# A change to a kernel

A Trainium2 kernel in raw Bass. Each change is traced through the code before it is run; then its result is given, and at the end why.

## The inputs

From the reference program:

~~~python
kernel_name = 'mk_conv_seq_d2_conv_nchw512_3912d8'
~~~

The reference program's inputs, by name, type and shape:

~~~text
x: float32 [8, 512, 32, 32]
L0_conv_Wq: float32 [512, 512]
L0_conv_bq: float32 [512]
L0_conv_Wk: float32 [512, 512]
L0_conv_bk: float32 [512]
L0_conv_Wv: float32 [512, 512]
L0_conv_bv: float32 [512]
L0_conv_Wo: float32 [512, 512]
L0_conv_bo: float32 [512]
L0_conv_Wsp: float32 [8, 512]
L0_conv_bsp: float32 [8]
L0_conv_Wse1: float32 [32, 512]
L0_conv_bse1: float32 [32]
L0_conv_Wse2: float32 [512, 32]
L0_conv_bse2: float32 [512]
L0_conv_gamma: float32 [512]
L0_conv_beta: float32 [512]
L1_conv_PE: float32 [32, 32, 32]
L1_conv_Wq: float32 [256, 512]
L1_conv_bq: float32 [256]
L1_conv_Wk: float32 [256, 512]
L1_conv_bk: float32 [256]
L1_conv_Wv: float32 [512, 512]
L1_conv_bv: float32 [512]
L1_conv_W1: float32 [512, 512]
L1_conv_b1: float32 [512]
L1_conv_W2: float32 [512, 512]
L1_conv_b2: float32 [512]
~~~

## The kernel

This version passes the check below. Parts that the changes do not touch are left out, as marked.

~~~python
from contextlib import ExitStack
import concourse.bass as bass
from concourse import mybir
F32 = mybir.dt.float32
F32R = mybir.dt.float32r
ALU = mybir.AluOpType
ACT = mybir.ActivationFunctionType
AX_X = mybir.AxisListType.X
P = 128
B, C, H, W = 8, 512, 32, 32
N = H * W
HALF = 512
NH = N // HALF
CC = C // P
HEADS = 8
PAIRS = HEADS // 2
D = C // HEADS
NT = N // P
TILES = 2 * NT
GT = TILES // NH
SE = C // 16
# ... lines 22 to 30 left out
FIRST = 0
# ... lines 32 to 39 left out
def layer0(nc, x, w_qkv, w_out, vec, w_sp, b_sp, w_se1, b_se1, w_se2, ident_d, mask_d, y):
    with ExitStack() as ctx:
# ... lines 42 to 45 left out
        def sem(name):
            return ctx.enter_context(nc.semaphore(name))
# ... lines 48 to 51 left out
        vecs = sb("vecs0", [P, len(V0) * CC])
        eps = sb("eps", [P, 1])
        bias = sb("bias", [P, 2])
        wsp = sb("wsp", [P, CC, HEADS])
        bsp = sb("bsp", [HEADS, 2])
        wse1 = sb("wse1", [P, CC, SE])
# ... lines 58 to 62 left out
        xf = sb("xf", [P, CC, N])
# ... lines 64 to 77 left out
        full = sb("full", [P, HALF])
        high = [sb(f"qk_high{o}", [P, N], F32R) for o in range(2)]
        low = [sb(f"qk_low{o}", [P, N], F32R) for o in range(2)]
        q1 = [sb(f"q1_{j}", [P, N], F32R) for j in range(2)]
        k1 = [sb(f"k1_{j}", [P, N], F32R) for j in range(2)]
        qk2 = sb("qk2", [D + 4, 2, 2, N], F32R)
        q2, k2 = ([qk2[:, o, j, :] for j in range(2)] for o in range(2))
        vt = sb("vt0", [P, NT, P])
        prob = sb("prob", [P, 2, N])
        pt = sb("pt", [P, 2, NT, HALF])
        nmax = sb("nmax0", [P, TILES])
        zsum = sb("zsum0", [P, TILES])
        zinv = sb("zinv0", [P, TILES])
        zdiag = sb("zdiag", [P, 2, HALF])
        zrow = sb("zrow", [P, HALF])
        ps_s = [ps(f"ps_s{i}", [P, N]) for i in range(2)]
# ... lines 94 to 101 stand in the diff
        x_in = sem("x_in")
        wqk_in, wv_in = sem("wqk_in"), sem("wv_in")
        mask_out = sem("mask_out")
        mask_in = sem("mask_in")
        q_in, k_in = sem("q_in"), sem("k_in")
        y_out = sem("y_out")
        sp_ps = sem("sp_ps")
        sp_e = sem("sp_e")
        mask_ok = sem("mask_ok")
        pool_ok = sem("pool_ok")
        se1_ps, hid_ok, se2_ps, sez_ok, see_ok = (sem(n) for n in ("se1_ps", "hid_ok", "se2_ps", "sez_ok", "see_ok"))
        cw_ok = sem("cw_ok")
        xf_ok = sem("xf_ok")
        qk_ps = sem("qk_ps")
        full_ok = sem("full_ok")
# ... lines 117 to 120 left out
        v_ok = sem("v_ok")
# ... lines 122 to 129 left out
        zrow_ok = sem("zrow_ok")
# ... lines 131 to 145 left out
        def vec_at(name, c):
            return vecs[:, V0[name] + c:V0[name] + c + 1]
        def halves(t, g):
            return t[:, g * HALF:(g + 1) * HALF]
        QK_AT = {i: [] for i in range(TILES)}
        for n in range(4 * CC):
            QK_AT[1 + n // 2 if n < 4 else n - 1 if n != 8 else n].append((n // CC, n % CC))
        ENDS = {i: n for i in range(TILES) for n, c in QK_AT[i] if c == CC - 1}
        SP_AT = (1, 2)
        POOL_AT = range(CC)
        SQUEEZE_AT, EXCITE_AT, GATE_AT = 10, 11, 12
        PARTS = NH * CC
        PART_AT = (3, 4, 5, 8, 9, 10, 11, 12)
        PSUM_QK = (1, 1, 0, 0)
# ... lines 160 to 168 stand in the diff
                    sp.dma_start(wqk[:], w_qkv[pair, :, :, 0:2 * P].rearrange("o p c n -> (o p) c n")).then_inc(wqk_in, 16)
                def load_v(pair):
                    sp.dma_start(wv[:], w_qkv[pair, :, :, 2 * P:].rearrange("o p c n -> (o p) c n")).then_inc(wv_in, 16)
                load_qk(slice(0, 1))
                load_v(slice(0, 1))
                sp.dma_start(ident[:], ident_d).then_inc(ident_in, 16)
                sp.dma_start(wo[:], w_out).then_inc(wo_in, 16)
                sp.wait_ge(const_ok, 1)
                def gates(k, nxt):
                    sp.wait_ge(mask_ok, k + 1)
                    sp.dma_start(mask_d[:, 1:4, :], mrow[:]).then_inc(mask_out, 16)
                    sp.dma_start(mask_d[:, 0:1, :], mrow[:, 0:1, :]).then_inc(mask_out, 16)
# ... lines 181 to 187 stand in the diff
                        sp.wait_ge(s_ps, k * TILES)
                    sp.wait_ge(low_ok, k * 4 + 2)
                    for j in range(2):
                        own = slice(D * j, D * j + D)
# ... lines 192 to 197 stand in the diff
                    sp.wait_ge(low_ok, k * 4 + 4)
                    for j in range(2):
                        own = slice(D * j, D * j + D)
                        sp.dma_start(k1[j][0:D, :].bitcast(F32), high[1][own, :].bitcast(F32)).then_inc(k_in, 16)
# ... lines 202 to 216 stand in the diff
                                     yt[:, c, :]).then_inc(y_out, 16)
                sp.wait_ge(y_out, B * CC * 16 + 1)
                sp.wait_ge(x_in, (B + 1 + CC) * 16)
                sp.wait_ge(wqk_in, (B * PAIRS + 2) * 16)
                sp.wait_ge(wv_in, (B * PAIRS + 1) * 16)
                sp.wait_ge(mask_in, (B * PAIRS + 1) * MASK_COPIES)
                sp.wait_ge(q_in, (B * PAIRS + 1) * COPIES)
                sp.wait_ge(k_in, (B * PAIRS + 1) * COPIES)
            @block.tensor
            def _(pe):
                def spatial(k, g):
                    if g:
# ... lines 229 to 239 stand in the diff
                def squeeze(k):
                    pe.wait_ge(pool_ok, (k + 1) * CC)
                    for c in range(CC):
                        mm = pe.matmul(ps_o[0:SE, 0:1], wse1[:, c, :], pooled[:, c:c + 1],
                                       start=c == 0, stop=c == CC - 1)
                    mm.then_inc(se1_ps, 1)
                def excite(k):
                    pe.wait_ge(hid_ok, k + 1)
                    for c in range(CC):
                        mm = pe.matmul(ps_o[:, 1 + c:2 + c], wse2[:, c * P:(c + 1) * P], hid[:],
                                       start=True, stop=True)
                    mm.then_inc(se2_ps, 1)
                def quarter(k, n, c, dst):
                    if n == 0 and c == 0:
                        pe.wait_ge(wqk_in, (k + 1) * 16)
                    mm = pe.matmul(dst, wqk[:, c, n // NH * P:(n // NH + 1) * P], halves(xf[:, c, :], n % NH),
                                   start=c == 0, stop=c == CC - 1)
                    if c == CC - 1:
                        mm.then_inc(qk_ps, 1)
                def queries_keys(k, n):
                    for c in range(CC):
                        quarter(k, n, c, halves(ps_s[PSUM_QK[n]], n % NH))
# ... lines 262 to 274 stand in the diff
                        j, t = i % 2, i // 2
                        if i >= 2:
                            pe.wait_ge(exp_ok, it * TILES + i - 1)
                        for g in range(NH):
                            pe.matmul(halves(ps_s[j], g), q1[j][:, t * P:(t + 1) * P], halves(k1[j], g),
                                      start=True, stop=False)
                            mm = pe.matmul(halves(ps_s[j], g), q2[j][:, t * P:(t + 1) * P], halves(k2[j], g),
                                           start=False, stop=True)
                        mm.then_inc(s_ps, 1)
                    def turn(i):
                        pe.wait_ge(exp_ok, it * TILES + i + 1)
                        for h, copied in ((0, pt_a), (1, pt_d)):
                            if i:
                                pe.wait_ge(copied, it * TILES + i)
# ... lines 289 to 292 left out
                    def weigh(g):
                        end = GT * g + GT - 1
                        pe.wait_ge(pt_a, it * TILES + end + 1)
                        pe.wait_ge(pt_d, it * TILES + end + 1)
                        if g:
                            pe.wait_ge(at_ok, it * NH + g)
                            if last:
                                pe.wait_ge(sez_ok, b + 2)
                        else:
                            pe.wait_ge(v_ok, it * 2 + 2)
                        for m in range(NT):
                            for j in range(2):
                                own = slice(D * j, D * j + D)
                                pe.matmul(ps_o[own, :], vt[:, m, own], pt[:, j, m, :],
                                          start=m == 0, stop=m == NT - 1)
                        pe.wait_ge(diag_ok, it * TILES + end + 1)
                        if last:
                            pe.wait_ge(part_ok, b * PARTS + (PARTS if g else 3))
                        else:
                            pe.wait_ge(full_ok, (it + 1) * 4 + 2 * g + 2)
                        for j in range(2):
                            mm = pe.matmul(ps_p[D * j:D * j + D, :], ones[:], zdiag[:, j, :], start=True, stop=True)
                        mm.then_inc(o_ps, 1)
                    def part(n):
                        if n == 0:
                            pe.wait_ge(wo_in, 16)
                            pe.wait_ge(at_ok, it * NH)
                            pe.wait_ge(sp_e, b * 2 + 4)
                        elif PART_AT[n - 1] < GT <= PART_AT[n]:
                            pe.wait_ge(zrow_ok, it * NH + 2)
                        else:
                            pe.wait_ge(part_ok, b * PARTS + n)
                        for c in range(CC - 1):
                            mm = pe.matmul(ps_p[:], wo[:, c, n // NH * P:(n // NH + 1) * P],
# ... lines 327 to 335 stand in the diff
                                part(PART_AT.index(i))
                            if i == SQUEEZE_AT:
                                pe.wait_ge(at_ok, it * NH + 1)
                                squeeze(b + 1)
                            if i == EXCITE_AT:
                                excite(b + 1)
                        else:
                            for n, c in QK_AT[i]:
                                if c == 0 and n == 0:
                                    pe.wait_ge(v_ok, it * 2 + 2)
                                elif c == 0 and n == 2:
                                    pe.wait_ge(zrow_ok, it * NH + 2)
# ... lines 348 to 359 stand in the diff
                        turn(i)
                        filler(i)
                        if i == GT - 1:
# ... lines 363 to 373 stand in the diff
                for n in range(4):
                    queries_keys(0, n)
                pe.wait_ge(ident_in, 16)
                with pe.Fori(0, B) as b:
                    with pe.Fori(0, PAIRS - 1) as p:
                        attend(pe.snap(b * PAIRS + p), False)
                    it = pe.snap(b * PAIRS + PAIRS - 1)
                    attend(it, True)
                    for g in range(NH):
                        if g:
                            pe.wait_ge(at_ok, (b + 1) * NH * PAIRS)
                        for o in range(CC - 1):
# ... lines 386 to 390 left out
                    for g in range(NH):
# ... lines 392 to 399 left out
                    for g in range(NH):
# ... lines 401 to 415 left out
            def _(act):
                def spatial(k, g):
                    act.wait_ge(sp_ps, k * 2 + g + 1)
                    act.activation(halves(gate, g), ps_p[0:HEADS, :], ACT.Exp, bias=bsp[:, 1:2],
# ... lines 420 to 427 left out
                def gated(k, c):
                    if c == 0:
                        act.wait_ge(cw_ok, k + 1)
                    if k is not FIRST:
                        act.wait_ge(part_ok, (k - 1) * PARTS + NH * (c + 1))
                    act.activation(xf[:, c, :], xraw[:, c, :], ACT.Identity, scale=cw[:, c:c + 1]).then_inc(xf_ok, 1)
                def biases(p):
                    act.activation(bias[:, 0:1], vecs[:, bass.ds(p + V0["bq"], 1)], ACT.Identity, scale=SCALE0)
                    act.activation(bias[:, 1:2], vecs[:, bass.ds(p + V0["bk"], 1)], ACT.Identity).then_inc(bias_ok, 1)
                def quarter(k, n, src):
                    if n == 0:
                        act.wait_ge(bias_ok, k + 1)
                    act.wait_ge(qk_ps, k * 4 + n + 1)
                    if n or k is not FIRST:
                        act.wait_ge(low_ok, k * 4 + n)
                    if n < NH:
                        ins = act.activation(full[:], src, ACT.Identity, bias=bias[:, 0:1], scale=SCALE0)
                    else:
                        ins = act.activation(full[:], src, ACT.Identity, bias=bias[:, 1:2])
                    ins.then_inc(full_ok, 1)
                def queries_keys(k, n):
                    quarter(k, n, halves(ps_s[PSUM_QK[n]], n % NH))
# ... lines 450 to 456 stand in the diff
                        if i >= 2:
                            act.wait_ge(t_ps, (it * TILES + i) * 2 - 2)
                        act.activation(prob[:, i % 2, :], ps_s[i % 2][:], ACT.Exp, bias=nmax[:, i:i + 1],
                                       accum_out=zsum[:, i:i + 1]).then_inc(exp_ok, 1)
                    def copy_t(i):
                        act.wait_ge(t_ps, (it * TILES + i) * 2 + 1)
                        q = i // 2 % 4
                        act.activation(pt[:, i % 2, 0:4, q * P:(q + 1) * P],
                                       ps_t[:, 0:HALF].rearrange("p (m n) -> p m n", m=4),
                                       ACT.Identity).then_inc(pt_a, 1)
                    def copy_z(g):
                        act.wait_ge(o_ps, it * NH + g + 2)
# ... lines 469 to 487 stand in the diff
                        elif last and i == SQUEEZE_AT:
                            squeeze(b + 1)
                        elif last and i == GATE_AT:
                            excite(b + 1)
# ... lines 492 to 498 stand in the diff
                squeeze(0)
                excite(0)
                act.sem_inc(y_out, 1)
                act.sem_inc(zrow_ok, 1)
                for c in range(CC):
                    gated(FIRST, c)
                biases(0)
                for n in range(4):
                    queries_keys(FIRST, n)
                with act.Fori(0, B) as b:
                    with act.Fori(0, PAIRS - 1) as p:
                        attend(act.snap(b * PAIRS + p), p, False)
                    it = act.snap(b * PAIRS + PAIRS - 1)
                    attend(it, None, True)
                    gated(b + 1, CC - 1)
                    for n in range(2):
                        queries_keys(it + 1, n)
                    for c in range(CC):
                        act.wait_ge(cen_ok, b * CC + c + 1)
                        act.activation(attn[:, c, :], yt[:, c, :], ACT.Square).then_inc(sq_ok, 1)
                        if c >= CC - 2:
                            queries_keys(it + 1, c)
                    act.wait_ge(var_ps, b + 1)
                    act.activation(std[:], ps_t[:, 0:NT], ACT.Sqrt, bias=eps[:]).then_inc(std_ok, 1)
                    act.wait_ge(rstd_ps, b + 1)
                    act.activation(total[:], ps_t[:], ACT.Identity).then_inc(rstd_ok, 1)
            @block.vector
# ... lines 526 to 539 stand in the diff
                    dve.tensor_tensor(sez[:], ps_o[:, 1:1 + CC], vecs[:, V0["bse2"]:V0["bse2"] + CC],
                                      ALU.add).then_inc(sez_ok, 1)
                    dve.wait_ge(see_ok, k + 1)
                    link(dve.tensor_scalar(sez[:], sez[:], 1.0, None, ALU.add), k)
                    dve.reciprocal(cw[:], sez[:]).then_inc(cw_ok, 1)
                def mask(k, steps):
                    for n in steps:
                        part = slice(n % 4 * N // 4, (n % 4 + 1) * N // 4)
                        if n < 4:
                            dve.wait_ge(sp_e, k * 2 + n // 2 + 1)
                            link(dve.tensor_scalar(gate[:, part], gate[:, part], 1.0, None, ALU.add), k)
                            last = dve.reciprocal(gate[:, part], gate[:, part])
                        elif n == 4:
# ... lines 553 to 560 left out
                        elif n == 5:
# ... lines 562 to 584 left out
                def split(k, n):
                    own = (n // NH, n % NH)
                    dve.wait_ge(full_ok, k * 4 + n + 1)
# ... lines 588 to 591 left out
                def part(b, n):
                    o, g = n // NH, n % NH
# ... lines 594 to 596 left out
                    dve.scalar_tensor_tensor(halves(yt[:, o, :], g), ps_p[:], vec_at("bo", o), halves(xf[:, o, :], g),
# ... lines 598 to 603 left out
                def attend(it, p, last):
                    def maxima(i):
                        dve.wait_ge(s_ps, it * TILES + i + 1)
                        dve.tensor_reduce(nmax[:, i:i + 1], ps_s[i % 2][:], AX_X, ALU.max,
                                          negate=True).then_inc(max_ok, 1)
                    def copy_t(i):
                        q = i // 2 % 4
                        dve.wait_ge(t_ps, (it * TILES + i) * 2 + 2)
                        dve.tensor_copy(pt[:, i % 2, 4:8, q * P:(q + 1) * P],
                                        ps_t[:, HALF:N].rearrange("p (m n) -> p m n", m=4)).then_inc(pt_d, 1)
                        dve.reciprocal(zinv[:, i:i + 1], zsum[:, i:i + 1]).then_inc(zinv_ok, 1)
                    def place(g):
                        dve.wait_ge(zrow_ok, it * NH + g + 2)
                        dst = attn[:, bass.ds(p, 1), g * HALF:(g + 1) * HALF].rearrange("p o n -> p (o n)")
                        dve.tensor_tensor(dst, ps_o[:], zrow[:], ALU.mult).then_inc(mul_ok, 1)
                        dve.wait_ge(mul_ok, it * NH + g + 1)
                        dve.tensor_scalar(dst, dst, vecs[:, bass.ds(p + V0["bv"], 1)], None,
# ... lines 621 to 623 left out
                    for i in range(TILES):
                        if i < TILES - 2:
                            maxima(i + 2)
                        copy_t(i)
                        if i == GT:
                            place(0)
                        if last and i in POOL_AT:
                            pool(b + 1, i)
                        if last and i == GATE_AT:
                            excite(b + 1)
                        if not last and i - 1 in ENDS:
                            split(it + 1, ENDS[i - 1])
                        if last and i in PART_AT:
                            part(b, PART_AT.index(i))
                        if last and i in MASK_AT:
                            mask(b + 1, MASK_AT[i])
                    place(1)
                dve.memset(mean_w[:], 1.0 / C)
                dve.memset(ones[:], 1.0)
# ... lines 643 to 649 stand in the diff
                excite(0)
                for steps, n in ((range(4), 0), ((4, 5), 1), ((6, 7, 8), 2), ((), 3)):
                    mask(0, steps)
                    split(0, n)
                with dve.Fori(0, B) as b:
                    with dve.Fori(0, PAIRS - 1) as p:
                        attend(dve.snap(b * PAIRS + p), p, False)
                    it = dve.snap(b * PAIRS + PAIRS - 1)
                    ch[0] = 0
                    attend(it, PAIRS - 1, True)
                    assert ch[0] == STEPS, ch[0]
                    for c in range(CC):
                        dve.wait_ge(wo_ps, b * CC + c + 1)
                        dve.wait_ge(part_ok, b * PARTS + NH * (c + 1))
# ... lines 664 to 668 left out
                        split(it + 1, n)
                    dve.wait_ge(mean_ps, b + 1)
                    for c in range(CC):
                        dve.tensor_tensor(yt[:, c, :], yt[:, c, :], ps_t[:], ALU.subtract).then_inc(cen_ok, 1)
                    split(it + 1, 2)
                    dve.wait_ge(sq_ok, b * CC + 2)
                    add_up(b * SUMS + CC - 1, attn, 1)
                    split(it + 1, 3)
                    for c in range(2, CC):
                        dve.wait_ge(sq_ok, b * CC + c + 1)
                        add_up(b * SUMS + CC - 1, attn, c)
                    dve.wait_ge(std_ok, b + 1)
                    dve.reciprocal(istd[:], std[:]).then_inc(istd_ok, 1)
# ... lines 682 to 688 stand in the diff
                        for i in range(TILES):
                            if i % GT == 0:
                                pool.wait_ge(o_ps, it * NH + i // GT + 1)
                            pool.wait_ge(zinv_ok, it * TILES + i + 1)
                            q = i // 2 % 4
                            pool.tensor_tensor(zdiag[:, i % 2, q * P:(q + 1) * P], ident[:],
                                               zinv[:, i:i + 1].broadcast_to([P, P]), ALU.mult).then_inc(diag_ok, 1)
                    for c in range(CC):
                        pool.wait_ge(sq_ok, b * CC + c + 1)
                        pool.tensor_tensor(yt[:, c, :], yt[:, c, :], vec_at("gamma", c).broadcast_to([P, N]),
                                           ALU.mult).then_inc(gamma_ok, 1)
                    pool.wait_ge(rstd_ok, b + 1)
                    for c in range(CC):
# ... lines 702 to 706 left out
def layer1(nc, y, w_qkv, w1_d, w2_d, vec, bv_d, pe_d, out):
    with ExitStack() as ctx:
# ... lines 709 to 712 left out
        def sem(name):
            return ctx.enter_context(nc.semaphore(name))
        w1 = sb("w1", [P, CC, C])
        w2 = sb("w2", [P, CC, C])
        vecs = sb("vecs1", [P, len(V1) * CC])
# ... lines 718 to 726 left out
        vt = [sb(f"vt1_{u}", [P, NT, P]) for u in range(2)]
# ... lines 728 to 734 left out
        nmax = sb("nmax1", [P, TILES])
        nms = sb("nms", [P, TILES])
        zsum = sb("zsum1", [P, TILES])
        zinv = sb("zinv1", [P, TILES])
        ps_s = [ps(f"ps1_s{i}", [P, N]) for i in range(2)]
        ps_o = ps("ps1_o", [P, N])
        ps_p = ps("ps1_p", [P, N])
        const_in = sem("const1_in")
        mlp_in = sem("mlp_in")
        x_in = sem("x1_in")
# ... lines 745 to 750 left out
        full_ok, high_ok, low_ok = sem("full1_ok"), sem("high1_ok"), sem("low1_ok")
        v_ok = sem("v1_ok")
# ... lines 753 to 759 left out
        at_ok = sem("at1_ok")
        part_ps = sem("part1_ps")
        part_ok = sem("part1_ok")
        h_ps = sem("h_ps")
        z01_ok, z23_ok, zc_ok, e_ok, num_ok, ln_ok, inv_ok = (
            sem(n) for n in ("z01_ok", "z23_ok", "zc_ok", "e_ok", "num_ok", "ln_ok", "inv1_ok"))
        mish_ok = sem("mish_ok")
        r_ps = sem("r_ps")
        res_ok = sem("res1_ok")
        zn_ok = sem("zn_ok")
        newton_ok = sem("newton_ok")
        MOVES = 16 * 16
# ... lines 772 to 778 stand in the diff
            @block.sync
            def _(sp):
                sp.dma_start(wpair[0][:], w_qkv[0]).then_inc(w_in[0], 16)
                sp.dma_start(xin[:], y[0]).then_inc(x_in, 16)
                for dst, src in ((vecs, vec), (pos, pe_d)):
                    sp.dma_start(dst[:], src).then_inc(const_in, 16)
                sp.dma_start(bv[:], bv_d.partition_broadcast(P)).then_inc(const_in, 16)
                sp.dma_start(wpair[1][:], w_qkv[1]).then_inc(w_in[1], 16)
                for dst, src in ((w1, w1_d), (w2, w2_d)):
                    sp.dma_start(dst[:], src).then_inc(mlp_in, 16)
                def operands(k, u):
                    for q_at, k_at, part, ready in (((0, 1), (0, 2), high, high_ok), ((2, 3), (1, 3), low, low_ok)):
                        sp.wait_ge(ready, k + 1)
                        for j in range(2):
                            for at in q_at:
                                sp.dma_start(qs[u][j][at * DQ:(at + 1) * DQ, :].bitcast(F32),
                                             part[DQ * j:DQ * j + DQ, :].bitcast(F32)).then_inc(op_in, 16)
                            for at in k_at:
                                sp.dma_start(ks[u][j][at * DQ:(at + 1) * DQ, :].bitcast(F32),
                                             part[QS1 + DQ * j:QS1 + DQ * j + DQ, :].bitcast(F32)).then_inc(op_in, 16)
# ... lines 799 to 801 left out
                operands(0, 0)
                sp.sem_inc(out_done, 1)
                with sp.Fori(0, B) as b:
                    nxt = sp.snap((b + 1) % B)
                    for u in range(PAIRS):
                        it = sp.snap(b * PAIRS + u)
                        weights(it, u)
                        if u == 0:
                            sp.wait_ge(out_done, b * CC * 16 + 1)
                            sp.dma_start(res[:], y[bass.ds(b, 1)].rearrange("o p c n -> (o p) c n")).then_inc(r_in, 16)
                        if u == PAIRS - 1:
                            sp.dma_start(xin[:], y[bass.ds(nxt, 1)].rearrange("o p c n -> (o p) c n")).then_inc(x_in, 16)
                        operands(it + 1, (u + 1) % 2)
                    for c in range(CC):
                        sp.wait_ge(res_ok, b * CC + c + 3)
                        sp.dma_start(out[bass.ds(b, 1), c * P:(c + 1) * P, :].rearrange("o p n -> (o p) n"),
                                     res[:, c, :]).then_inc(out_done, 16)
                sp.wait_ge(out_done, B * CC * 16 + 1)
                sp.wait_ge(x_in, (B + 1) * 16)
# ... lines 821 to 824 left out
            def _(pe):
                def chunk_product(dst, w, src, done):
                    for g in range(NH):
                        for c in range(CC):
                            mm = pe.matmul(halves(dst, g), w(c), halves(src(c), g), start=c == 0, stop=c == CC - 1)
                    mm.then_inc(done, 1)
                def qk_quarter(k, u, n):
                    g = n // 2
                    for c in range(2 * (n % 2), 2 * (n % 2) + 2):
                        mm = pe.matmul(halves(ps_p, g), wpair[u % 2][:, c, 0:P], halves(xin[:, c, :], g),
# ... lines 835 to 837 left out
                def v_tiles(k, u, tiles):
                    for m in tiles:
                        for c in range(CC):
                            mm = pe.matmul(ps_p[:, m * P:(m + 1) * P], xin[:, c, m * P:(m + 1) * P],
                                           wpair[u % 2][:, c, P:2 * P], start=c == 0, stop=c == CC - 1)
                    if m == NT - 1:
                        mm.then_inc(v_ps, 1)
                def scores(it, u, t, first_of=None):
                    for j in range(2):
                        if first_of is not None:
                            pe.wait_ge(res_ok, first_of * CC + j + 1)
                        pe.wait_ge(exp_ok, it * TILES + 2 * t + j + 1)
                        for g in range(NH):
                            mm = pe.matmul(halves(ps_s[j], g), ks[u % 2][j][:, t * P:(t + 1) * P],
                                           halves(qs[u % 2][j], g), start=True, stop=True)
                        mm.then_inc(s_ps, 1)
                def weigh(it, t):
# ... lines 855 to 857 left out
                    for g in range(NH):
# ... lines 859 to 862 left out
                pe.wait_ge(x_in, 16)
# ... lines 864 to 866 left out
                pe.wait_ge(full_ok, 1)
                v_tiles(0, 0, range(V_MLP))
                with pe.Fori(0, B) as b:
                    def part(it, n):
                        if n == 0:
                            pe.wait_ge(mlp_in, 2 * 16)
                            pe.wait_ge(v_ok, it + 1)
                        elif n >= 2:
                            pe.wait_ge(part_ok, b * PARTS + n - 1)
                        for c in range(CC - 1):
                            mm = pe.matmul(halves(ps_p, n % 2), w1[:, c, n // 2 * P:(n // 2 + 1) * P],
                                           halves(attn[:, c, :], n % 2), start=c == 0, stop=c == CC - 2)
                        mm.then_inc(part_ps, 1)
                    for u in range(PAIRS):
                        it = pe.snap(b * PAIRS + u)
                        k, last = it + 1, u == PAIRS - 1
                        if u == 0:
                            pe.wait_ge(op_in, (it + 1) * MOVES)
                            scores(it, u, 0, first_of=b)
                            v_tiles(it, 0, range(V_MLP, NT))
                        for t in range(NT):
                            if t < NT - 1:
                                scores(it, u, t + 1)
                            elif not last:
# ... lines 891 to 896 left out
                            if 0 <= n < 4:
                                if n == 0:
                                    pe.wait_ge(v_ok, it + 1)
                                    pe.wait_ge(w_in[(u + 1) % 2], (b * 2 + (u + 1) // 2 + 1) * 16)
                                    if last:
                                        pe.wait_ge(x_in, (b + 2) * 16)
                                        pe.wait_ge(part_ok, (b + 1) * PARTS)
                                qk_quarter(k, u + 1, n)
                            elif not last and t < V_STEP + len(V_TILES):
                                if t == V_STEP:
                                    pe.wait_ge(full_ok, it + 2)
                                v_tiles(k, u + 1, V_TILES[t - V_STEP])
                    pe.wait_ge(at_ok, (b + 1) * PAIRS + 1)
                    for o in range(2):
                        for g in range(NH):
                            mm = pe.matmul(halves(ps_s[o], g), w1[:, CC - 1, o * P:(o + 1) * P],
                                           halves(attn[:, CC - 1, :], g), start=True, stop=True)
                        mm.then_inc(h_ps, 1)
                    for o in range(2, CC):
                        pe.wait_ge(z01_ok, b * 2 + o - 1)
# ... lines 917 to 925 stand in the diff
                                pe.wait_ge(z23_ok, b * 2 + o + 1)
                            for g in range(NH):
                                mm = pe.matmul(halves(ps_s[o], g), w2[:, c, o * P:(o + 1) * P], halves(hid[:, c, :], g),
                                               start=c == 0, stop=c == CC - 1)
                            if c == CC - 1:
                                mm.then_inc(r_ps, 1)
                    for o in range(2, CC):
                        pe.wait_ge(res_ok, b * CC + o + 1)
                        chunk_product(ps_s[o % 2], lambda c: w2[:, c, o * P:(o + 1) * P],
                                      lambda c: hid[:, c, :], r_ps)
            @block.scalar
            def _(act):
                act.sem_inc(exp_ok, 2)
                act.sem_inc(at_ok, 1)
                act.wait_ge(const_in, 3 * 16)
                def exps(it, t):
                    for j in range(2):
                        i = 2 * t + j
                        act.wait_ge(nms_ok, it * TILES + i + 1)
                        act.wait_ge(o_ps, it * NT + t + 1)
                        act.activation(prob[:, t % 2, j, :], ps_s[j][:], ACT.Exp, bias=nms[:, i:i + 1],
                                       scale=SCALE1, accum_out=zsum[:, i:i + 1]).then_inc(exp_ok, 1)
                def qk_high(k):
                    act.wait_ge(full_ok, k + 1)
                    if k is not FIRST:
                        act.wait_ge(op_in, k * MOVES)
                    act.activation(high[:], full[:], ACT.Identity).then_inc(high_ok, 1)
                def part(b, n):
                    act.wait_ge(part_ps, b * PARTS + n + 1)
                    o = n // 2
                    act.activation(halves(hid[:, o, :], n % 2), halves(ps_p, n % 2), ACT.Identity,
                                   bias=vecs[:, V1["b1"] + o:V1["b1"] + o + 1]).then_inc(part_ok, 1)
                qk_high(FIRST)
                with act.Fori(0, B) as b:
                    exps(act.snap(b * PAIRS), 0)
                    for u in range(PAIRS):
                        it = act.snap(b * PAIRS + u)
# ... lines 963 to 973 left out
                    def hidden(c):
                        act.wait_ge(h_ps, b * CC + c + 1)
                        act.activation(hid[:, c, :], ps_s[c % 2][:], ACT.Identity,
                                       bias=vecs[:, V1["b1"] + c:V1["b1"] + c + 1]).then_inc(z23_ok, 1)
# ... lines 978 to 992 left out
            def _(dve):
# ... lines 994 to 996 left out
                dve.wait_ge(const_in, 3 * 16)
                def qk_full(k, u):
                    dve.wait_ge(qk_ps, k + 1)
                    dve.scalar_tensor_tensor(full[:], ps_p[:], vecs[:, V1["bqk"] + u:V1["bqk"] + u + 1],
                                             pos[:], ALU.add, ALU.add).then_inc(full_ok, 1)
# ... lines 1002 to 1004 left out
                def pair_values(k, u):
                    dve.wait_ge(v_ps, k + 1)
                    dve.tensor_tensor(vt[u % 2][:], ps_p[:].rearrange("p (m n) -> p m n", m=NT),
                                      bv[:, u * P:(u + 1) * P].rearrange("p (o n) -> p o n", o=1)
                                      .broadcast_to([P, NT, P]), ALU.add).then_inc(v_ok, 1)
                def maxima(it, t):
                    for j in range(2):
                        i = 2 * t + j
                        dve.wait_ge(s_ps, it * TILES + i + 1)
                        dve.tensor_reduce(nmax[:, i:i + 1], ps_s[j][:], AX_X, ALU.max,
                                          negate=True).then_inc(max_ok, 1)
                        dve.wait_ge(max_ok, it * TILES + i + 1)
                        dve.tensor_scalar(nms[:, i:i + 1], nmax[:, i:i + 1], SCALE1, None,
                                          ALU.mult).then_inc(nms_ok, 1)
                def scaled(it, u, t):
                    dve.wait_ge(exp_ok, it * TILES + 2 * t + 4)
# ... lines 1021 to 1023 left out
                    for j in range(2):
                        last = dve.tensor_scalar(vs[:, t % 2, j, :], vt[u % 2][:, t, D * j:D * j + D],
# ... lines 1026 to 1029 left out
                with dve.Fori(0, B) as b:
                    first_pair = dve.snap(b * PAIRS)
                    maxima(first_pair, 0)
                    pair_values(first_pair, 0)
                    for u in range(PAIRS):
                        it = dve.snap(b * PAIRS + u)
                        last = u == PAIRS - 1
                        for t in range(NT):
# ... lines 1038 to 1042 left out
                            elif not last:
# ... lines 1044 to 1048 left out
                    def bounded(c):
                        if c < 2:
                            dve.wait_ge(h_ps, b * CC + c + 1)
                            dve.wait_ge(part_ok, b * PARTS + NH * (c + 1))
                            dve.tensor_tensor(hid[:, c, :], ps_s[c][:], hid[:, c, :], ALU.add).then_inc(z01_ok, 1)
# ... lines 1054 to 1090 left out
                    for c in range(CC):
                        dve.wait_ge(r_ps, b * CC + c + 1)
                        dve.scalar_tensor_tensor(res[:, c, :], ps_s[c % 2][:], vecs[:, V1["b2"] + c:V1["b2"] + c + 1],
                                                 res[:, c, :], ALU.add, ALU.add).then_inc(res_ok, 1)
def build(nc, x, w0_qkv, w0_out, vec0, w_sp, b_sp, w_se1, b_se1, w_se2, ident, w1_qkv, w1, w2, vec1, bv1, pos, out):
    mask_d = nc.dram_tensor("mask_rows", (HEADS, 4, N), F32, kind="Internal").ap()
    y = nc.dram_tensor("layer0_out", (B, P, CC, N), F32, kind="Internal").ap()
    layer0(nc, x, w0_qkv, w0_out, vec0, w_sp, b_sp, w_se1, b_se1, w_se2, ident, mask_d, y)
    layer1(nc, y, w1_qkv, w1, w2, vec1, bv1, pos, out)
def kernel(**inputs):
# ... lines 1101 to 1109 left out
    l0 = {k: arr(f"L0_conv_{k}") for k in ("Wq", "Wk", "Wv", "Wo", "Wsp", "Wse1", "Wse2", "bq", "bk", "bv", "bo",
                                            "bsp", "bse1", "bse2", "gamma", "beta")}
# ... lines 1112 to 1116 left out
    given = {
# ... lines 1118 to 1121 left out
        "w_sp": turned(l0["Wsp"]),
        "b_sp": np.ascontiguousarray(l0["bsp"].reshape(HEADS, 1)),
        "w_se1": turned(l0["Wse1"]),
# ... lines 1125 to 1140 left out
~~~

## The check

Each version is built for the chip and then run in the instruction-level simulator with its race detector on. The run must end, and the outputs must be finite and agree with the reference within bounds. A version can fail by a data race, a semaphore race, a deadlock, NaN or inf, wrong values, a read of memory that it has not written, or a refusal by the build. The simulator fills memory that was never written with NaN and refuses most reads of bytes that still belong to an earlier tile.

## Change 1, to the kernel above

~~~diff
--- before.py
+++ after.py
@@ -94,8 +94,10 @@
         ps_t = ps("ps_t", [P, N])
         ps_o = ps("ps_o", [P, HALF])
         ps_p = ps("ps_p", [P, HALF])
+        v_dst = (ps_s[1][:, 0:HALF], ps_p[:])
         wo_dst = (ps_s[0], ps_s[1], ps_t, ps_s[0])
         const_in = sem("const_in")
+        wsp_in = sem("wsp_in")
         ident_in = sem("ident_in")
         wo_in = sem("wo_in")
         const_ok = sem("const_ok")
@@ -160,9 +162,10 @@
         with nc.Block() as block:
             @block.sync
             def _(sp):
+                sp.dma_start(wsp[:], w_sp).then_inc(wsp_in, 16)
                 for c in range(CC):
                     sp.dma_start(xraw[:, c, :], x[0, :, c, :]).then_inc(x_in, 16)
-                for dst, src in ((wsp[:], w_sp), (bsp[:, 0:1], b_sp), (vecs[:], vec), (wse1[:], w_se1),
+                for dst, src in ((bsp[:, 0:1], b_sp), (vecs[:], vec), (wse1[:], w_se1),
                                  (bse1[:], b_se1), (wse2[:], w_se2)):
                     sp.dma_start(dst, src).then_inc(const_in, 16)
                 def load_qk(pair):
@@ -181,7 +184,7 @@
                     sp.wait_ge(xf_ok, (k + 1) * CC)
                     sp.dma_start(xraw[:], x[nxt].rearrange("o p c n -> (o p) c n")).then_inc(x_in, 16)
                     sp.wait_ge(mask_out, (k + 1) * 32)
-                def operands(k, p, own_pair, nxt):
+                def query_operands(k, own_pair):
                     if k is not FIRST:
                         sp.wait_ge(v_ps, k * 2)
                         load_v(own_pair)
@@ -192,6 +195,7 @@
                         sp.dma_start(q1[j][0:D, :].bitcast(F32), high[0][own, :].bitcast(F32)).then_inc(q_in, 16)
                         sp.dma_start(q1[j][D:P, :].bitcast(F32), low[0][own, :].bitcast(F32)).then_inc(q_in, 16)
                         sp.dma_start(q2[j][0:D, :].bitcast(F32), high[0][own, :].bitcast(F32)).then_inc(q_in, 16)
+                def key_operands(k, p, nxt):
                     both = mask_d[bass.ds(p * 2, 2)].rearrange("j r n -> r j n")
                     sp.dma_start(qk2[D:D + 2, 0, :, :].bitcast(F32), both[2:4]).then_inc(mask_in, 16)
                     sp.dma_start(qk2[D:D + 4, 1, :, :].bitcast(F32), both).then_inc(mask_in, 16)
@@ -202,15 +206,20 @@
                         sp.dma_start(k1[j][D:P, :].bitcast(F32), high[1][own, :].bitcast(F32)).then_inc(k_in, 16)
                         sp.dma_start(k2[j][0:D, :].bitcast(F32), low[1][own, :].bitcast(F32)).then_inc(k_in, 16)
                     load_qk(nxt)
+                query_operands(FIRST, None)
                 gates(0, slice(1, 2))
-                operands(0, 0, None, slice(1, 2))
+                key_operands(FIRST, 0, slice(1, 2))
                 with sp.Fori(0, B) as b:
                     ahead = sp.snap((b + 2) % B)
                     with sp.Fori(0, PAIRS - 1) as p:
                         nxt = sp.snap((p + 2) % PAIRS)
-                        operands(sp.snap(b * PAIRS + p + 1), p + 1, bass.ds(p + 1, 1), bass.ds(nxt, 1))
+                        k = sp.snap(b * PAIRS + p + 1)
+                        query_operands(k, bass.ds(p + 1, 1))
+                        key_operands(k, p + 1, bass.ds(nxt, 1))
                     gates(sp.snap(b + 1), bass.ds(ahead, 1))
-                    operands(sp.snap(b * PAIRS + PAIRS), 0, slice(0, 1), slice(1, 2))
+                    k = sp.snap(b * PAIRS + PAIRS)
+                    query_operands(k, slice(0, 1))
+                    key_operands(k, 0, slice(1, 2))
                     for c in range(CC):
                         sp.wait_ge(res_ok, b * CC + c + 1)
                         sp.dma_start(y[bass.ds(b, 1), :, c, :].rearrange("o p n -> (o p) n"),
@@ -229,11 +238,8 @@
                         pe.wait_ge(sp_e, k * 2 + 1)
                     elif k is not FIRST:
                         pe.wait_ge(v_ok, (k * PAIRS) * 2)
-                    if k is not FIRST:
-                        pe.wait_ge(x_in, (k + CC) * 16)
-                    for c in range(CC):
-                        if k is FIRST:
-                            pe.wait_ge(x_in, (c + 1) * 16)
+                    pe.wait_ge(x_in, (k + CC) * 16)
+                    for c in range(CC):
                         mm = pe.matmul(ps_p[0:HEADS, :], wsp[:, c, :], halves(xraw[:, c, :], g),
                                        start=c == 0, stop=c == CC - 1)
                     mm.then_inc(sp_ps, 1)
@@ -262,13 +268,14 @@
                 def attend(it, last):
                     def values(g):
                         if g:
-                            pe.wait_ge(v_ok, it * 2 + 1)
+                            pe.wait_ge(zrow_ok, it * NH + 1)
                         else:
                             pe.wait_ge(wv_in, (it + 1) * 16)
-                            pe.wait_ge(zrow_ok, it * NH + 1)
+                            pe.wait_ge(full_ok, (it + 1) * 4)
                         for m in range(4):
                             for c in range(CC):
-                                mm = pe.matmul(ps_p[:, m * P:(m + 1) * P], xf[:, c, (4 * g + m) * P:(4 * g + m + 1) * P],
+                                mm = pe.matmul(v_dst[g][:, m * P:(m + 1) * P],
+                                               xf[:, c, (4 * g + m) * P:(4 * g + m + 1) * P],
                                                wv[:, c, :], start=c == 0, stop=c == CC - 1)
                         mm.then_inc(v_ps, 1)
                     def scores(i):
@@ -327,9 +334,7 @@
                                            halves(attn[:, c, :], n % NH), start=c == 0, stop=c == CC - 2)
                         mm.then_inc(part_ps, 1)
                     def filler(i):
-                        if i == 0:
-                            values(1)
-                        elif last:
+                        if last:
                             if i in SP_AT:
                                 spatial(b + 1, SP_AT.index(i))
                             if i in PART_AT:
@@ -348,12 +353,14 @@
                                 elif c == 0:
                                     pe.wait_ge(full_ok, (it + 1) * 4 + n)
                                 quarter(it + 1, n, c, ps_p[:])
+                    values(0)
                     pe.wait_ge(q_in, (it + 1) * COPIES)
                     pe.wait_ge(mask_in, (it + 1) * MASK_COPIES)
                     pe.wait_ge(k_in, (it + 1) * COPIES)
                     scores(0)
+                    pe.wait_ge(v_ok, it * 2 + 1)
                     scores(1)
-                    values(0)
+                    values(1)
                     for i in range(TILES):
                         if i < TILES - 2 and i != GT:
                             scores(i + 2)
@@ -363,11 +370,12 @@
                             scores(i + 3)
                             weigh(0)
                     weigh(1)
-                pe.wait_ge(const_in, 6 * 16)
-                pe.wait_ge(const_ok, 1)
+                pe.wait_ge(wsp_in, 16)
                 pe.sem_inc(o_ps, 1)
                 for g in range(NH):
                     spatial(FIRST, g)
+                pe.wait_ge(const_in, 5 * 16)
+                pe.wait_ge(const_ok, 1)
                 squeeze(0)
                 excite(0)
                 pe.wait_ge(xf_ok, CC)
@@ -450,7 +458,7 @@
                 def attend(it, p, last):
                     def values(g):
                         act.wait_ge(v_ps, it * 2 + g + 1)
-                        act.activation(vt[:, 4 * g:4 * g + 4, :], ps_p[:].rearrange("p (m n) -> p m n", m=4),
+                        act.activation(vt[:, 4 * g:4 * g + 4, :], v_dst[g].rearrange("p (m n) -> p m n", m=4),
                                        ACT.Identity).then_inc(v_ok, 1)
                     def exps(i):
                         act.wait_ge(max_ok, it * TILES + i + 1)
@@ -469,19 +477,18 @@
                         if g:
                             act.wait_ge(mul_ok, it * NH + g)
                         act.activation(zrow[:], ps_p[:], ACT.Identity).then_inc(zrow_ok, 1)
+                    values(0)
                     exps(0)
                     biases(0 if last else p + 1)
                     for i in range(TILES):
                         if i < TILES - 1:
                             exps(i + 1)
                         if i == 0:
-                            values(0)
+                            values(1)
                         if i == GT:
                             copy_z(0)
                         copy_t(i)
-                        if i == 0:
-                            values(1)
-                        elif not last and i in ENDS:
+                        if not last and i in ENDS:
                             quarter(it + 1, ENDS[i], ps_p[:])
                         elif last and i in SP_AT:
                             spatial(b + 1, SP_AT.index(i))
@@ -492,7 +499,7 @@
                         elif last and i > GATE_AT:
                             gated(b + 1, i - GATE_AT - 1)
                     copy_z(1)
-                act.wait_ge(const_in, 6 * 16)
+                act.wait_ge(const_in, 5 * 16)
                 act.wait_ge(const_ok, 1)
                 for g in range(NH):
                     spatial(0, g)
@@ -526,14 +533,14 @@
             def _(dve):
                 ch = [0]
                 MASK_STEPS = 9
-                MASK_AT = {2: (0,), 4: (1,), 5: (2,), 6: (3,), 9: (4,), 10: (5,), 11: (6,), 13: (7,), 14: (8,)}
+                MASK_AT = {2: (0,), GT - 1: (1, 2, 3), 9: (4,), 10: (5,), TILES - 1: (6, 7, 8)}
                 STEPS = 1 + 4 * 2 + 2 + 3 + 2
                 def link(ins, k):
                     ch[0] += 1
                     ins.then_inc(dchain, 1)
                     dve.wait_ge(dchain, k * STEPS + ch[0])
                 def pool(k, c):
-                    dve.wait_ge(x_in, c * 16 + 16 if k is FIRST else (k + CC) * 16)
+                    dve.wait_ge(x_in, (k + CC) * 16)
                     dve.tensor_reduce(pooled[:, c:c + 1], xraw[:, c, :], AX_X, ALU.add).then_inc(pool_ok, 1)
                 def excite(k):
                     dve.wait_ge(se2_ps, k + 1)
@@ -643,7 +650,7 @@
                 dve.memset(eps[:], LN_EPS)
                 for j in range(2):
                     dve.memset(q2[j][D:D + 4, :].bitcast(F32), 1.0)
-                dve.wait_ge(const_in, 6 * 16)
+                dve.wait_ge(const_in, 5 * 16)
                 dve.tensor_scalar(bsp[:, 1:2], bsp[:, 0:1], -1.0, None, ALU.mult).then_inc(const_ok, 1)
                 for c in range(CC):
                     pool(FIRST, c)
@@ -682,7 +689,7 @@
             @block.gpsimd
             def _(pool):
                 pool.wait_ge(ident_in, 16)
-                pool.wait_ge(const_in, 6 * 16)
+                pool.wait_ge(const_in, 5 * 16)
                 with pool.Fori(0, B) as b:
                     with pool.Fori(0, PAIRS) as p:
                         it = pool.snap(b * PAIRS + p)
@@ -772,7 +779,8 @@
         QK_STEP, V_STEP = 0, 4
         V_TILES = ([0, 1, 2], [3, 4, 5], [6, 7])
         PARTS = 2 * NH
-        V_MLP = 5
+        V_BEFORE = {0: range(0, 4), 2: range(4, 7)}
+        V_MLP = 7
         def halves(t, g):
             return t[:, g * HALF:(g + 1) * HALF]
         with nc.Block() as block:
@@ -917,9 +925,10 @@
                         chunk_product(ps_s[o % 2], lambda c: w1[:, c, o * P:(o + 1) * P],
                                       lambda c: attn[:, c, :], h_ps)
                     for c in range(CC):
-                        if c == 2:
+                        if c == 0:
                             pe.wait_ge(full_ok, (b + 1) * PAIRS + 1)
-                            v_tiles(0, 0, range(V_MLP))
+                        if c in V_BEFORE:
+                            v_tiles(0, 0, V_BEFORE[c])
                         pe.wait_ge(mish_ok, b * CC + c + 1)
                         for o in range(2):
                             if c == 0:
~~~

### Trace

1. Hunks in order.
   - A `v_dst` tuple of PSUM views and a semaphore `wsp_in` are added.
   - SP loads `wsp` first, on its own semaphore; `const_in` carries five loads.
   - `operands` is split into `query_operands` and `key_operands`; at the start the query half runs before `gates(0)`.
   - PE `spatial` waits for all of x.
   - PE `values(0)` moves to the front of `attend`, into `ps_s[1][:, 0:HALF]`. `values(1)` stays in `ps_p`, after `scores(1)`.
   - PE waits on `wsp_in` before spatial and on constants after it.
   - ACT reads `v_dst[g]`, with `values(0)` first and `values(1)` at i=0.
   - `const_in` waits drop to 5*16.
   - DVE's `MASK_AT` and `pool` wait change.
   - Layer 1: `V_MLP` goes from 5 to 7, `V_BEFORE` is added, and the `full_ok` wait moves to c=0.

2. Constants. The list holds bsp, vecs, wse1, bse1, wse2: five increments of 16. ACT, DVE, Pool and PE all wait for 80. `wsp` is read only by PE in `spatial`, after `pe.wait_ge(wsp_in, 16)`. ACT's spatial reads `bsp[:, 1:2]` after `const_ok`. PE's `squeeze(0)` reads wse1 after both waits. One semaphore more is small against the 256 on the core, of which some are reserved.

3. Waits on x. Four chunk loads give 64, and `(k + CC) * 16` is 64 at k=0. At k=1 it is 80, the load in `gates(0)`. The Trainium skill's DMA page says that only the full increment means all data landed, and that DMAs sharing a semaphore can fill each other's count. Waiting for the whole sum suits that. The fifth load waits `xf_ok` 4, which follows `cw_ok`, hence all pools, and `mask_ok`, hence both spatial halves. It cannot overtake these readers.

4. SP split. Does `query_operands(FIRST, None)` before `gates(0)` block? It waits `low_ok` 2, from DVE `split(0, 0)` and `split(0, 1)`. These need ACT quarters, which need `qk_ps`, `wqk_in` (issued earlier) and `xf_ok` from gated chunks. No printed producer needs SP's `gates(0)`. Its writes are q1 and rows 0:D of q2, while the memset covers rows D:D+4. `key_operands` keeps its mask reads after `gates`, whose end waits `mask_out` 32. In the loops the two halves run back to back in the old order, so `s_ps` at k*TILES still precedes the mask rows, and `load_qk` stays after `low_ok` k*4+4.

5. Is `ps_s[1]` free when `values(0)` starts?
   - it=0: `PSUM_QK = (1, 1, 0, 0)` puts quarters 0 and 1 there. ACT reads them into `full`, and `full_ok` 4 means all four are read.
   - it=1: the last users were tile 15 of it=0. PE's `turn(15)` waits `exp_ok` 16, and that exp itself waited for the max. `full_ok` 8 needs quarter 3, read at ACT i=14.
   - First pair of the next batch (it=4): the output product for chunk 1 and then quarters 0 and 1 occupied it. The quarters' ACT reads reach `full_ok` 20 before the write.
   The earlier handover from the output product to those quarters is outside the change. The bank is free in all three cases.

6. Could that wait deadlock? At it, `full_ok` (it+1)*4 comes from quarters of the previous attend or tail. PE issued those before entering this attend, and DVE's splits free `full` on the way. `wv_in` (it+1)*16 is met by the load after `v_ps` it*2, counted by the previous `values(1)`. At a batch boundary SP runs `gates` first. Its `mask_ok` comes from DVE i=15 and `xf_ok` from `gated(b + 1, CC - 1)`, neither requiring the next attend. It does not cycle.

7. Reading `values(0)` and reusing its bank. ACT waits `v_ps` it*2+1 and copies 512 columns as 4 by 128 into `vt[:, 0:4]`. PE may meanwhile run `scores(0)`, which writes `ps_s[0]`, different banks. Then `pe.wait_ge(v_ok, it * 2 + 1)` precedes `scores(1)`, the first overwrite of `ps_s[1]`. ACT reaches `values(0)` before `exps(0)`, so PE's wait does not depend on a later exp. Old `vt` readers were `weigh(1)` of it-1; ACT's preceding `copy_z(1)` waited its `o_ps`. Each product has its own columns and finishes its four-chunk group before the next starts, so bit clearing in the bank is harmless.

8. `values(1)` into `ps_p`. Its wait `zrow_ok` it*2+1: at it=0 the single seed 1, issued by ACT after its spatial reads; at it=1, 3, meaning both `copy_z`; at it=31, 63. The final `copy_z(1)` is the last reader of `ps_p`, after the quarters or parts that `weigh(1)` waited for. ACT reads at i=0 after `exps(1)`, whose scores PE already issued. Next `ps_p` writers are quarter 0 at i=1, waiting `v_ok` it*2+2, or `spatial(b+1, 0)`, waiting (b+1)*8, equal to (it+1)*2 for the last pair. `weigh(0)` also waits it*2+2. This closes.

9. `MASK_AT`. GT=8, so keys are 2, 7, 9, 10, 15 and steps 0 to 8 appear once, ascending. Steps 1 to 3 at i=7 wait `sp_e` from fillers at PE i=1 and 2, which do not need DVE past those tiles. Excite at 12 now precedes steps 6 to 8; `link` numbers instructions in trace order, so `dchain` stays consistent and the `STEPS` assertion total is unchanged. Steps 4 to 8 are in omitted lines; their order among themselves is kept. SP uses `mask_ok` only after the attend's operands.

10. Layer 1 tiles. The prologue writes 0 to 6, and u=0 writes `range(7, 8)`, whose m=7 increments `v_ps` once. At the batch end c=0 writes 0 to 3 and c=2 writes 4 to 6: complete, no duplicate. Could `full_ok` (b+1)*4+1 at c=0 come too late? Between the old and new places PE only accumulates chunks 0 and 1; `r_ps` is raised at c==CC-1. Nothing on another engine can depend on those matmuls, so moving the wait earlier cannot form a new cycle. Its producer `qk_full` depends on `qk_ps`, issued in the pair loop. That same read frees `ps_p`; `xin` and weights were waited for by the quarters. Starting tile 7 later clears bits in bank 1 but leaves data, as the PSUM page of the Trainium skill states.

11. Operand legality: `v_dst` entries are PSUM views, written by PE 128 columns at a time inside one bank and read by ACT. Both are legal. No SBUF or PSUM allocation grows.

12. The riskiest new access is `values(0)` in `ps_s[1]`; `full_ok` (it+1)*4 and `turn(15)`'s exp wait guard entry, and `v_ok` it*2+1 guards the following overwrite. No fault emerged; the remaining doubt is in the omitted mask and tail lines. The forecast is a pass.

Verdict before the run: it passes the check (chance of passing: 88 in 100).

### Result

The version passed the check.

## Why change 1 passed

A near version failed with a semaphore race:

~~~text
SemaphoreRace: PE (I-260) waits for semaphore $105 x_in >= 16, which can be met by SP (I-53) (incremented it to 16) and also by SP (I-56) (incremented it to 64): on hardware the wait may pass after either.
~~~

From that version to this one:

~~~diff
--- before.py
+++ after.py
@@ -239,9 +239,6 @@
                     elif k is not FIRST:
                         pe.wait_ge(v_ok, (k * PAIRS) * 2)
-                    if k is not FIRST:
-                        pe.wait_ge(x_in, (k + CC) * 16)
-                    for c in range(CC):
-                        if k is FIRST:
-                            pe.wait_ge(x_in, (c + 1) * 16)
+                    pe.wait_ge(x_in, (k + CC) * 16)
+                    for c in range(CC):
                         mm = pe.matmul(ps_p[0:HEADS, :], wsp[:, c, :], halves(xraw[:, c, :], g),
                                        start=c == 0, stop=c == CC - 1)
@@ -544,5 +541,5 @@
                     dve.wait_ge(dchain, k * STEPS + ch[0])
                 def pool(k, c):
-                    dve.wait_ge(x_in, c * 16 + 16 if k is FIRST else (k + CC) * 16)
+                    dve.wait_ge(x_in, (k + CC) * 16)
                     dve.tensor_reduce(pooled[:, c:c + 1], xraw[:, c, :], AX_X, ALU.add).then_inc(pool_ok, 1)
                 def excite(k):
~~~

The place most easily broken is the wait on x. Four separate DMAs each add 16 to `x_in`, so 16, 32 and 48 are intermediate sums that different DMAs can produce. The near version kept `pe.wait_ge(x_in, (c + 1) * 16)` for the first batch, and the message says that PE's wait for `x_in >= 16` can be met by SP (I-53) and also by SP (I-56). PE could then read `xraw[:, 0, :]` before that chunk has landed.

This version waits for `(k + CC) * 16`, which is 64 at k=0, in both `spatial` and `pool`: the full sum of all DMAs then issued. At k=1 it is 80, and the fifth load is issued only after `xf_ok`, so nothing else can fill either count. The rule comes from the message, and the Trainium skill's DMA page supports it: DMAs in flight on one semaphore can fill each other's count.

The other risk, `values(0)` in `ps_s[1]`, is kept right by `pe.wait_ge(full_ok, (it + 1) * 4)` before the write and `pe.wait_ge(v_ok, it * 2 + 1)` before `scores(1)`.

On a chip. No chip run of this version is shown, and a pass in the simulator leaves that open.

The trace in hindsight. Step 3 decided it: 64 and 80 are full sums, and the step named the shared-semaphore hazard that the near version's message shows. Steps 5 to 9 recount correctly: `full_ok` 4, 8 and 20, `zrow_ok` 1, 3 and 63, and `MASK_AT` keys 2, 7, 9, 10, 15. Step 9 rested on left-out mask lines, and step 12 left the tail lines as a doubt; the pass settles both for the simulator.

To carry over. When several DMAs in flight increment one semaphore, check that each wait on it counts in full every one whose increment is ordered neither after the wait nor after the increments that the wait counts, as the Trainium skill's DMA page supports.
